# A change to a kernel

A Trainium2 kernel in raw Bass. Each change is traced through the code before it is run; then its result is given, and at the end why.

## The inputs

From the reference program:

~~~python
kernel_name = 'mk_cond_seq_d4_seqx_r8_6aba9f'
~~~

The reference program's inputs, by name, type and shape:

~~~text
x: float32 [2, 512, 128]
itok_B_0_15: int32 [2]
condB_theta: float32 [2]
condB_phi: float32 [2]
itok_B_34_63: int32 [2]
fside_Bx16xSxS_0: float32 [2, 16, 512, 512]
itok_B_6_14: int32 [2]
mask_Bx1xSxS_bk0: bool [2, 1, 512, 512]
L0_cond_down_W: float32 [32, 128]
L0_cond_down_b: float32 [32]
L0_cond_up_W: float32 [128, 32]
L0_cond_up_b: float32 [128]
L0_cond_expert_W: float32 [16, 32, 32]
L0_cond_expert_b: float32 [16, 32]
L0_cond_domain_emb: float32 [16, 32]
L0_cond_ln_gamma: float32 [128]
L0_cond_ln_beta: float32 [128]
L2_cond_W_ada: float32 [128, 256]
L2_cond_b_ada: float32 [256]
L2_cond_Wq: float32 [128, 128]
L2_cond_bq: float32 [128]
L2_cond_Wk: float32 [128, 128]
L2_cond_bk: float32 [128]
L2_cond_Wv: float32 [128, 128]
L2_cond_bv: float32 [128]
L2_cond_Wo: float32 [128, 128]
L2_cond_bo: float32 [128]
L2_cond_W1: float32 [128, 512]
L2_cond_b1: float32 [512]
L2_cond_W2: float32 [512, 128]
L2_cond_b2: float32 [128]
L2_cond_g2: float32 [128]
L2_cond_beta2: float32 [128]
L3_cond_ln_g: float32 [128]
L3_cond_ln_b: float32 [128]
L3_cond_subj_emb: float32 [32, 64]
L3_cond_hyp_w1: float32 [64, 128]
L3_cond_hyp_b1: float32 [128]
L3_cond_hyp_w2: float32 [128, 128]
L3_cond_hyp_b2: float32 [128]
L3_cond_sty_w1: float32 [128, 64]
L3_cond_sty_b1: float32 [64]
L3_cond_sty_w2: float32 [64, 256]
L3_cond_sty_b2: float32 [256]
L3_cond_router_w: float32 [128, 8]
L3_cond_exp_w1: float32 [8, 128, 512]
L3_cond_exp_b1: float32 [8, 512]
L3_cond_exp_w2: float32 [8, 512, 128]
L3_cond_exp_b2: float32 [8, 128]
~~~

## The kernel

This version passes the check below. Parts that the changes do not touch are left out, as marked.

~~~python
import math
from contextlib import ExitStack
import numpy as np
import concourse.bass as bass
from concourse import mybir
# ... lines 6 to 11 stand in the diff
AX_X = mybir.AxisListType.X
P = 128
B, S, D = 2, 512, 128
TOK = B * S
NT = TOK // P
QT = S // P
A = 32
E0 = 16
NH, DH = 16, 8
HG = 4
NG = B * NH // HG
FF = 512
FT = FF // P
NE = 8
# ... lines 26 to 29 left out
UNITS = NG * QT
RING = 6
# ... lines 32 to 37 left out
EARLY = (("ident", P), ("freq", 1), ("iota16", E0), ("row", 1), ("down", A))
LATE = (("w_ada", 2 * D), ("b_ada", 2), ("wq", D), ("wk", D), ("wv", D), ("wo", D), ("bq", 1), ("bk", 1),
        ("g2", 1), ("beta2", 1), ("ln_g", 1), ("ln_b", 1), ("router", NE), ("hyp_w2", D), ("hyp_b1", 1),
# ... lines 41 to 56 left out
def build(nc, x_t, early_d, late_d, pack32_d, up_d, pack64_d, rows_d, ids_d, ang_d, bias_d, mask_d,
          w1_d, w2_d, eb2_d, out_d):
    with ExitStack() as ctx:
        def sb(name, shape, dt=F32):
            return ctx.enter_context(nc.sbuf_tensor(name, shape, dt))
        def sem(name):
            return ctx.enter_context(nc.semaphore(name))
        def sems(name, n=B):
            return [sem(f"{name}{i}") for i in range(n)]
        bank = [ctx.enter_context(nc.psum_tensor(f"bank{i}", [P, 512], F32)) for i in range(8)]
        score_ps, turned_ps, ctx_ps, aux_ps = bank[0:4], bank[4:6], bank[6], bank[7]
        q_dram = nc.dram_tensor("q_parts", (B, PRODUCTS, D, S), BF16).ap()
        k_dram = nc.dram_tensor("k_parts", (B, PRODUCTS, D, S), BF16).ap()
# ... lines 70 to 73 left out
        rows = sb("rows", [P, width(ROWS)])
        up = sb("up", [A + 1, D])
        ids_i = sb("ids_i", [P, 6], I32)
        angles = sb("angles", [P, 4])
        eb2 = sb("eb2", [NE, D])
# ... lines 79 to 86 stand in the diff
        v_st = sb("v_st", [P, 2, QT, HG, 32])
        mask = sb("mask", [P, NT, S], U8)
        mask_bf = sb("mask_bf", [P, QT, S], BF16)
        diag_masked = sb("diag_masked", [P, P], BF16)
        ctx_t = sb("ctx_t", [P, NH // HG, S])
        row_max = sb("row_max", [P, RING * HG])
        all_masked = sb("all_masked", [P, 3, NT])
        xt = sb("xt", [P, TOK])
        xn = sb("xn", [P, NT, D])
        zn = sb("zn", [P, NT, D])
        stats = sb("stats", [P, NT, 6])
        moments = sb("moments", [P, NT, 2])
        rstd = sb("rstd", [P, NT])
        minus_half = sb("minus_half", [P, QT])
        small = sb("small", [P, 64])
        ctx_r = sb("ctx_r", [P, 2, NH])
        ctx_n = sb("ctx_n", [P, QT, D])
        ctx_nt = sb("ctx_nt", [P, S])
        h_t = sb("h_t", [P, S])
        ff_g = sb("ff_g", [P, 2, S])
# ... lines 107 to 122 stand in the diff
                 .rearrange("p (i n s) -> p i n s", i=2, n=PARTS) for b in range(B)]
        sel_prod = flat[0:A, 4096:4096 + B * A * E0].rearrange("p (b o e) -> p b o e", b=B, o=A)
        sel_w = flat[0:A, 5120:5120 + B * A].rearrange("p (b o) -> p b o", b=B)
        ad_h = flat[0:A, 6144:6144 + TOK]
        ad_e = flat[0:A + 1, 12288:12288 + TOK]
# ... lines 128 to 137 stand in the diff
                             "in_mask", "in_eb2"))
        bias_in = sems("bias_in", RING)
        experts_in = sems("experts_in", NE)
        stacks_out = sems("stacks_out")
        stack_in = sems("stack_in", NH // HG)
        dve_step, pool_step = sem("dve_step"), sem("pool_step")
        (ids_ready, trig_ready, sin_done, silu_exp_done, silu_ready, ada_done, ada_ready, sel_ready, down_done,
         gelu_ready, expert_done, expert_ready, up_done, ones_ready, rot_ready, swap_done) = (
            sem(n) for n in ("ids_ready", "trig_ready", "sin_done", "silu_exp_done", "silu_ready", "ada_done",
                             "ada_ready", "sel_ready", "down_done", "gelu_ready", "expert_done", "expert_ready",
                             "up_done", "ones_ready", "rot_ready", "swap_done"))
        var_ready, rstd_ready, norm_ready = sems("var_ready"), sems("rstd_ready"), sems("norm_ready")
        turned, affine_done = sems("turned"), sems("affine_done")
        qk_proj, qk_float, part_hi, rest_ready, part_mid, part_lo, v_proj, v_ready, v_pad, primed = (
            sem(n) for n in ("qk_proj", "qk_float", "part_hi", "rest_ready", "part_mid", "part_lo", "v_proj",
                             "v_ready", "v_pad", "primed"))
        seeded = sems("seeded", HG)
        (qk_done, sum_done, shift_done, tr_done, exp_done, v_staged, pv_done, ctx_copied, mask_bf_ready) = (
            sem(n) for n in ("qk_done", "sum_done", "shift_done", "tr_done", "exp_done", "v_staged", "pv_done",
                             "ctx_copied", "mask_bf_ready"))
        hyp_in, hyp_mm, abs_ready, softplus_exp, softplus_done, gam_ready = (
            sem(n) for n in ("hyp_in", "hyp_mm", "abs_ready", "softplus_exp", "softplus_done", "gam_ready"))
        (ctx_turned, ctx_scaled, ctx_back, ctx_back_copied, wo_done, ff1_done, ff_half, ff_ready,
         ff2_done, t_var, t_rstd, route_in, logits_done, logit_max, logit_exp, comb_ready, comb_turned, comb_t_ready,
         eb2_done, base_added) = (
            sems(n) for n in ("ctx_turned", "ctx_scaled", "ctx_back", "ctx_back_copied", "wo_done", "ff1_done",
# ... lines 164 to 171 stand in the diff
                eng.wait_ge(semaphore, value)
        def chained(eng, semaphore):
            count = [0]
            def link(instruction):
                count[0] += 1
# ... lines 177 to 179 left out
        def half(b):
            return slice(QT * b, QT * b + QT)
        def tokens(b):
            return slice(S * b, S * b + S)
        def seeded_by_vector(unit, j):
            if j == 2:
                return unit % 2 == 1 if unit < UNITS // B else 2 * unit >= FINISH_AT[TURN_H]
            return j == 0
        def seeded_by_tensor(unit, j):
            return j == 3 and unit >= UNITS // B
# ... lines 190 to 195 left out
        seT, hid1, hid2, hid3 = style[0:SE, 0:2], style[:, 2:4], style[:, 4:6], style[0:SE, 6:8]
        gam, bet, soft_a, soft_e, soft_l = (style[:, 8:10], style[:, 10:12], style[:, 12:14], style[:, 14:16],
                                            style[:, 16:18])
        @block.sync
        def _(sp):
            sp.dma_start(early[:, :], early_d).then_inc(in_early, 16)
            for b in range(B):
                sp.dma_start(xt[:, tokens(b)], x_t[:, tokens(b)]).then_inc(in_xt[b], 16)
            sp.dma_start(up[:, :], up_d).then_inc(in_up, 16)
            sp.dma_start(rows[:, :], rows_d.partition_broadcast(P)).then_inc(in_rows, 16)
            sp.dma_start(late[:, :], late_d).then_inc(in_late, 16)
            sp.dma_start(pack64[:, :], pack64_d).then_inc(in_p64, 16)
# ... lines 208 to 214 left out
            def write_parts(b):
                for level, arrived in enumerate((part_hi, part_mid, part_lo)):
                    for kind, dram in enumerate((q_dram, k_dram)):
                        sp.wait_ge(arrived, 2 * b + kind + 1)
# ... lines 219 to 221 left out
                        source = parts[b][:, kind, level:level + 1, :].to_broadcast([P, len(rows_of), S])
                        sp.dma_start(dest.rearrange("r d s -> d r s"), source).then_inc(stacks_out[b], 16)
            def load_stack(group):
                b, g = group // (NH // HG), group % (NH // HG)
                for stack, dram in ((q_st, q_dram), (k_st, k_dram)):
                    source = dram[b].rearrange("r (g h c t) s -> g h r c (t s)", g=NH // HG, h=2, c=DH)
                    for h in range(2):
                        sp.dma_start(stack[64 * h:64 * h + 64, g, :, :].rearrange("p t s -> p (t s)"),
                                     source[g, h]).then_inc(stack_in[g], 16)
            for u in range(RING):
                load_bias(u)
            sp.dma_start(eb2[:, :], eb2_d).then_inc(in_eb2, 16)
            write_parts(0)
            sp.wait_ge(stacks_out[0], 16 * 2 * PARTS)
# ... lines 236 to 240 left out
            sp.wait_ge(stacks_out[1], 16 * 2 * PARTS)
            for u in range(RING, UNITS):
                sp.wait_ge(tr_done, HG * (u - RING + 1))
                load_bias(u)
                group = (u + RING) // QT
                if (u + RING) % QT == 0 and NH // HG <= group < NG:
                    sp.wait_ge(qk_done, HG * QT * (group - NH // HG + 1))
# ... lines 248 to 258 stand in the diff
        def _(pool):
            link = chained(pool, pool_step)
            link(pool.memset(minus_half[:, :], -0.5))
            pool.memset(ad_e[A:A + 1, :], 1.0).then_inc(ones_ready, 1)
            pool.wait_ge(ones_ready, 1)
            pool.wait_ge(ids_ready, 1)
            pool.wait_ge(in_early, 16)
            link(pool.tensor_scalar(trig_x[:, 0:2], trig_x[:, 0:2], C["freq"], 0.0, ALU.mult, ALU.add))
            link(pool.tensor_scalar(trig_k, trig_x, 1 / (2 * math.pi), ROUND, ALU.mult, ALU.add))
            link(pool.tensor_scalar(trig_k, trig_k, ROUND, 0.0, ALU.subtract, ALU.add))
            for part in TWO_PI:
                link(pool.tensor_scalar(trig[:, 0:6], trig_k, -part, 0.0, ALU.mult, ALU.add))
                link(pool.tensor_tensor(trig_x, trig_x, trig[:, 0:6], ALU.add))
            link(pool.tensor_scalar(trig_x, trig_x, PI_BELOW, -PI_BELOW, ALU.min, ALU.max))
            link(pool.tensor_scalar(trig_k, trig_x, 0.0, 2.0, ALU.max, ALU.mult))
            link(pool.tensor_tensor(trig_k, trig_x, trig_k, ALU.subtract))
# ... lines 275 to 281 left out
            link(pool.tensor_scalar(neg_sin, trig[:, 2:6], -1.0, 0.0, ALU.mult, ALU.add))
# ... lines 283 to 303 left out
            def swap(b):
                pool.wait_ge(norm_ready[b], 1)
                z = zn[:, half(b), :].rearrange("p t (i e) -> p t i e", e=2)
                o = swapped[:, half(b), :].rearrange("p t (i e) -> p t i e", e=2)
                w = rot_b[:, b:b + 1, :].to_broadcast([P, QT, D]).rearrange("p t (i e) -> p t i e", e=2)
                for e in range(2):
                    last = pool.tensor_tensor(o[:, :, :, e], z[:, :, :, 1 - e], w[:, :, :, e], ALU.mult)
# ... lines 311 to 318 left out
            pool.tensor_scalar(diag_masked[:, :], ident, MASKED, 0.0, ALU.mult, ALU.add)
            pool.tensor_copy(mask_bf[:, :, :], mask[:, half(1), :]).then_inc(mask_bf_ready, 1)
            def shift(unit, j):
                slot, n = unit % RING, (unit % RING) * HG + j
                pool.wait_ge(sum_done, HG * unit + j + 1)
                pool.tensor_scalar(ring[:, slot, j, :], ring[:, slot, j, :], -1.0, row_max[:, n:n + 1],
                                   ALU.mult, ALU.add).then_inc(shift_done, 1)
            def finish(b, step):
                if step in (PROJECT, FF2):
                    inverse_root(b, 2 if step == PROJECT else 3)
                if step == TURN_H3:
                    pool.wait_ge(t_var[b], 1)
                    pool.tensor_tensor(t_coef[:, 0, b:b + 1], t_coef[:, 0, b:b + 1], minus_half[:, 0:1], ALU.pow
                                       ).then_inc(t_rstd[b], 1)
            for s in range(UNITS + LAG):
                for j in range(HG):
                    if s < UNITS:
# ... lines 336 to 343 stand in the diff
            act.dma_start(angles[:, :], ang_d.partition_broadcast(P)).then_inc(in_angles, 16)
            act.dma_start(pack32[:, :], pack32_d).then_inc(in_p32, 16)
            act.wait_ge(in_p32, 16)
            for b in range(B):
                act.wait_ge(down_done, b + 1)
                act.activation(ad_h[:, tokens(b)], bank[b][0:A, :], ACT.Gelu, bias=W32["down_b"]
# ... lines 350 to 354 left out
            def root(b, n):
                act.wait_ge(var_ready[b], n + 1)
                act.activation(rstd[:, half(b)], rstd[:, half(b)], ACT.Sqrt).then_inc(rstd_ready[b], 1)
# ... lines 358 to 360 left out
            ps = bank[6]
            act.wait_ge(hyp_mm, 1)
            act.activation(seT, ps[0:SE, 0:2], ACT.Copy).then_inc(hyp_in, 1)
            act.wait_ge(hyp_mm, 2)
            act.activation(hid1, ps[:, 2:4], ACT.Relu, bias=L["hyp_b1"]).then_inc(hyp_in, 1)
            act.wait_ge(hyp_mm, 3)
            act.activation(hid2, ps[:, 4:6], ACT.Identity, bias=L["hyp_b2"]).then_inc(hyp_in, 1)
            act.wait_ge(hyp_mm, 4)
            act.activation(hid3, ps[0:SE, 6:8], ACT.Relu, bias=W64["sty_b1"]).then_inc(hyp_in, 1)
            act.wait_ge(hyp_mm, 5)
            act.activation(gam, ps[:, 8:10], ACT.Identity, bias=L["sty_b2"][:, 0:1])
            act.activation(bet, ps[:, 10:12], ACT.Identity, bias=L["sty_b2"][:, 1:2]).then_inc(hyp_in, 1)
# ... lines 373 to 394 left out
            act.activation(soft_l, soft_e, ACT.Ln, bias=1.0).then_inc(softplus_done, 1)
# ... lines 396 to 403 left out
            def exp(unit, j):
                group, qt = unit // QT, unit % QT
                if qt == 0 and j == 0:
                    wait(act, pv_done, QT * (group - 1))
                if unit == QT and j == 0:
                    act.wait_ge(stacks_out[1], 16 * 2 * PARTS)
                act.wait_ge(tr_done, HG * unit + j + 1)
                act.activation(probs[:, group % 2, j, :, qt * P:(qt + 1) * P],
                               turned_ps[j % 2][:, :].rearrange("p (k q) -> p k q", k=QT),
                               ACT.Exp, scale=-1.0).then_inc(exp_done, 1)
            def copy_ctx(group):
                act.wait_ge(pv_done, QT * (group + 1))
                if group >= NG // B:
                    act.wait_ge(ctx_turned[0], 2)
                act.activation(ctx_t[:, group % (NG // B), :], ctx_ps[:, :], ACT.Copy).then_inc(ctx_copied, 1)
            def finish(b, step):
                if step == TURN_BACK:
                    act.wait_ge(ctx_back[b], 1)
                    wait(act, wo_done[0], b)
                    act.activation(ctx_nt[:, :], aux_ps[:, :], ACT.Copy).then_inc(ctx_back_copied[b], 1)
                if step in (TURN_H, TURN_H3):
                    scale, offset = (L["g2"], L["beta2"]) if step == TURN_H else (L["ln_g"], L["ln_b"])
                    act.wait_ge(turned[b], 2 if step == TURN_H else 3)
                    act.activation(h_t[:, :], aux_ps[:, :], ACT.Identity, bias=offset, scale=scale
                                   ).then_inc(affine_done[b], 1)
                if step in (FF1_0, FF1_1, FF1_2, FF1_3):
                    f = step - FF1_0
                    act.wait_ge(ff1_done[b], f + 1)
                    wait(act, ff_ready[b], f - 1)
                    act.activation(ff_g[:, f % 2, :], aux_ps[:, :], ACT.Tanh, bias=b1_tanh[:, f:f + 1], scale=0.851)
                    wait(act, ff2_done[0], b)
# ... lines 435 to 442 stand in the diff
            for s in range(UNITS + LAG):
                if s % QT == 1 and s >= 2 * QT:
                    copy_ctx(s // QT - 2)
                for j in range(HG):
                    if 1 <= s <= UNITS:
                        exp(s - 1, j)
                    if s + 1 < UNITS and not seeded_by_vector(s + 1, j) and not seeded_by_tensor(s + 1, j):
                        seed(s + 1, j)
                    if j % 2 and 2 * s + j // 2 - 1 in FINISH:
                        finish(0, FINISH[2 * s + j // 2 - 1])
                if s % QT == 2 and s // QT < NG:
                    group = s // QT
                    wait(act, pv_done, QT * (group - 1))
                    act.wait_ge(v_ready, group // (NG // B) + 1)
                    act.wait_ge(v_pad, 1)
                    act.activation(v_st[:, group % 2, :, :, 0:VW].rearrange("p k h c -> p (k h) c"),
# ... lines 459 to 478 stand in the diff
                for t in range(QT):
                    last = pe.transpose(dest[:, t * P:(t + 1) * P], zn[:, QT * b + t, :], ident)
                last.then_inc(turned[b], 1)
            pe.wait_ge(in_early, 16)
            for b in range(B):
                pe.wait_ge(in_xt[b], 16)
                pe.matmul(bank[b][0:A, :], C["down"], xt[:, tokens(b)], start=True, stop=True).then_inc(down_done, 1)
            for b in range(B):
                for t in range(QT):
                    at = (QT * b + t) * P
                    pe.matmul(bank[4 + b][:, t * P:(t + 1) * P], xt[:, at:at + P], ident, start=(t == 0), stop=False,
# ... lines 490 to 492 left out
            for b in range(B):
                pe.wait_ge(sel_ready, b + 1)
                pe.wait_ge(gelu_ready, b + 1)
                pe.matmul(bank[2 + b][0:A, :], sel_w[:, b, :], ad_h[:, tokens(b)], start=True, stop=True
                          ).then_inc(expert_done, 1)
                pe.wait_ge(expert_ready, b + 1)
                for t in range(QT):
                    at = (QT * b + t) * P
                    last = pe.matmul(bank[4 + b][:, t * P:(t + 1) * P], ad_e[:, at:at + P], up[:, :],
# ... lines 502 to 505 left out
            for i in range(2):
                last = pe.matmul(bank[7][:, 2 * i:2 * i + 2], L["w_ada"][:, i * D:(i + 1) * D], silu,
# ... lines 508 to 513 left out
            for i, (m, w, x) in enumerate(steps):
                pe.wait_ge(hyp_in, i + 1)
                pe.matmul(bank[6][0:m, 2 * i:2 * i + 2], w, x, start=True, stop=True).then_inc(hyp_mm, 1)
# ... lines 517 to 521 left out
            for b in range(B):
# ... lines 523 to 527 left out
                for w, ps in (("wq", bank[(2, 5)[b]]), ("wk", bank[(3, 6)[b]])):
                    pe.matmul(ps[:, :], L[w], xt[:, tokens(b)], start=True, stop=True).then_inc(qk_proj, 1)
# ... lines 530 to 555 left out
            def turn_scores(unit, j):
                pe.wait_ge(shift_done, HG * unit + j + 1)
                wait(pe, exp_done, HG * unit + j - 1)
# ... lines 559 to 561 left out
                last.then_inc(tr_done, 1)
            def values(group, k):
                if k == 0:
                    pe.wait_ge(exp_done, HG * QT * (group + 1))
                    pe.wait_ge(v_staged, group + 1)
                    wait(pe, ctx_copied, group)
# ... lines 568 to 570 left out
                last.then_inc(pv_done, 1)
            def finish(b, step):
                if step in (TURN_CTX0, TURN_CTX1):
                    part = step - TURN_CTX0
                    pe.wait_ge(ctx_copied, NG // B * (b + 1))
                    wait(pe, ctx_scaled[b], part)
                    wait(pe, base_added[0], b)
# ... lines 578 to 600 left out
                if step in (FF1_0, FF1_1, FF1_2, FF1_3):
                    f = step - FF1_0
                    pe.wait_ge(affine_done[b], 2)
                    wait(pe, ff_half[b], f)
                    pe.matmul(aux_ps[:, :], L["w1"][:, f * P:(f + 1) * P], h_t[:, :], start=True, stop=True
                              ).then_inc(ff1_done[b], 1)
                if step == FF2:
                    pe.wait_ge(ff_ready[b], FT)
# ... lines 609 to 613 left out
                if step == ROUTE:
                    pe.wait_ge(route_in[b], 1)
                    for t in range(QT):
                        last = pe.matmul(aux_ps[:, t * NE:(t + 1) * NE], h3_t[:, (QT * b + t) * P:(QT * b + t + 1) * P],
                                         L["router"], start=True, stop=True)
                    last.then_inc(logits_done[b], 1)
                if step == TURN_GATES:
                    pe.wait_ge(comb_ready[b], 1)
                    for t in range(QT):
                        last = pe.transpose(aux_ps[0:NE, t * P:(t + 1) * P], route[:, 11, QT * b + t, :], ident)
                    last.then_inc(comb_turned[b], 1)
                if step == GATED_BIAS:
                    pe.wait_ge(comb_t_ready[b], 1)
                    pe.wait_ge(in_eb2, 16)
                    for t in range(QT):
                        last = pe.matmul(aux_ps[:, t * P:(t + 1) * P], comb_t[:, (QT * b + t) * P:(QT * b + t + 1) * P],
# ... lines 630 to 633 left out
            for s in range(UNITS + LAG):
                for j in (0, 2):
                    if s < UNITS:
                        score(s, j)
                        score(s, j + 1)
                    if 1 <= s <= UNITS:
                        turn_scores(s - 1, j)
                        turn_scores(s - 1, j + 1)
                    if j == 2 and s >= LAG:
# ... lines 643 to 681 stand in the diff
            dve.wait_ge(in_ids, 16)
            link(dve.tensor_copy(id_f, ids_i[:, :]))
            dve.tensor_scalar(trig_x[:, 0:2], id_f[:, 2:4], 0.01, 4000.0, ALU.mult, ALU.mult)
            dve.wait_ge(in_angles, 16)
            dve.tensor_copy(trig_x[:, 2:6], angles[:, :]).then_inc(ids_ready, 1)
# ... lines 687 to 690 left out
            for b in range(B):
                link(dve.tensor_scalar(hot[:, b, :], C["iota16"][0:A, :], dom[0:A, b:b + 1], None, ALU.is_equal))
                link(dve.tensor_tensor(sel_prod[:, b, :, :],
                                       W32["expert_w"].rearrange("a (o e) -> a o e", e=E0),
                                       hot[:, b:b + 1, :].to_broadcast([A, A, E0]), ALU.mult))
                link(dve.tensor_reduce(sel_w[:, b, :], sel_prod[:, b, :, :], AX_X, ALU.add))
                link(dve.tensor_tensor(sel_w[:, b, :], sel_w[:, b, :], W32["eye"], ALU.subtract))
                dve.scalar_tensor_tensor(sel_w[:, b, :], sel_w[:, b, :], valid[0:A, b:b + 1], W32["eye"],
                                         ALU.mult, ALU.add).then_inc(sel_ready, 1)
                dve.tensor_tensor(hot_prod[:, 2 * b, :], W32["expert_b"], hot[:, b, :], ALU.mult)
                link(dve.tensor_tensor(hot_prod[:, 2 * b + 1, :], W32["emb"], hot[:, b, :], ALU.mult))
                link(dve.tensor_reduce(emb_b[:, 2 * b:2 * b + 2], hot_prod[:, 2 * b:2 * b + 2, :], AX_X, ALU.add))
                link(dve.scalar_tensor_tensor(emb_b[:, 2 * b:2 * b + 1], emb_b[:, 2 * b:2 * b + 1],
                                              valid[0:A, b:b + 1], emb_b[:, 2 * b + 1:2 * b + 2],
                                              ALU.mult, ALU.add))
            link(dve.tensor_scalar(wrap, id_f[:, 4:6], 0.0, float(SUBJ), ALU.is_lt, ALU.mult))
            link(dve.tensor_tensor(style_cmp, id_f[:, 4:6], wrap, ALU.add))
            link(dve.tensor_scalar(style_cmp, style_cmp, 0.0, float(SUBJ - 1), ALU.max, ALU.min))
            dve.tensor_scalar(style_hot, style_cmp, C["row"], None, ALU.is_equal).then_inc(hyp_in, 1)
# ... lines 710 to 731 left out
            def tiles_of(ps):
                return ps[:, :].rearrange("p (t d) -> p t d", t=QT)
# ... lines 734 to 746 left out
            def q_and_k(b):
                for kind, (bias, scale) in enumerate(((L["bq"], 1 / math.sqrt(DH)), (L["bk"], 1.0))):
                    dve.wait_ge(qk_proj, 2 * b + kind + 1)
                    dve.tensor_scalar(qk_f[b][:, 2 * kind, :], bank[((2, 3), (5, 6))[b][kind]][:, :], bias, scale,
                                      ALU.add, ALU.mult).then_inc(qk_float, 1)
            def split(b, level, arrived, done):
                for kind in range(2):
                    dve.wait_ge(arrived, 2 * b + kind + 1)
                    dest = parts[b][:, kind, 2, :] if level else qk_f[b][:, 2 * kind + 1, :]
                    dve.tensor_tensor(dest, qk_f[b][:, 2 * kind + level, :], parts[b][:, kind, level, :],
                                      ALU.subtract).then_inc(done, 1)
# ... lines 758 to 772 left out
            dve.tensor_tensor(silu, silu, trig[:, 0:2], ALU.mult).then_inc(silu_ready, 1)
# ... lines 774 to 789 left out
            dve.scalar_tensor_tensor(soft_a, gam, -1.0, gam, ALU.mult, ALU.max).then_inc(abs_ready, 1)
# ... lines 791 to 796 left out
            def seed(unit, j):
# ... lines 798 to 802 left out
                dve.tensor_scalar(score_ps[j][:, :], mask[:, unit // (NG // B * QT) * QT + unit % QT, :], MASKED, None,
                                  ALU.mult).then_inc(seeded[j], 1)
            def add_bias(unit, j):
                slot, n = unit % RING, (unit % RING) * HG + j
                if j == 0:
                    dve.wait_ge(bias_in[slot], 16 * (unit // RING + 1))
# ... lines 809 to 818 left out
            def top_two(b):
# ... lines 820 to 825 left out
                for i in range(2):
                    top, first = tok(b, 2 + i), tok(b, 4 + i)
# ... lines 828 to 840 left out
                dve.tensor_tensor(rt(b, 11), rt(b, 10), per_token(tok(b, 6)), ALU.mult).then_inc(comb_ready[b], 1)
            def finish(b, step):
                residual = xn[:, half(b), :]
                if step in (TURN_CTX0, TURN_CTX1):
                    part = step - TURN_CTX0
                    dve.wait_ge(ctx_turned[b], part + 1)
                    t0 = 2 * part
                    context = aux_ps[:, 0:2 * NH * VW].rearrange("p (h c) -> p h c", c=VW)
                    r = ctx_r[:, :, :].rearrange("p t h -> p (t h)")
                    link(dve.reciprocal(r, context[:, :, DH]))
                    link(dve.tensor_tensor(ctx_r[:, :, :], ctx_r[:, :, :],
                                           all_masked[:, 2, QT * b + t0:QT * b + t0 + 2].unsqueeze(2)
                                           .to_broadcast([P, 2, NH]), ALU.add))
                    link(dve.tensor_tensor(ctx_n[:, t0:t0 + 2, :].rearrange("p t (h c) -> p (t h) c", c=DH),
                                           context[:, :, 0:DH], r.unsqueeze(2).to_broadcast([P, 2 * NH, DH]),
                                           ALU.mult))
                    dve.tensor_copy(small[:, 54:55], ctx_r[:, 0, 0:1]).then_inc(ctx_scaled[b], 1)
                if step == PROJECT:
                    dve.wait_ge(wo_done[b], 1)
                    link(dve.tensor_tensor(residual, tiles_of(aux_ps), R["bo"].unsqueeze(1).to_broadcast([P, QT, D]),
                                           ALU.add))
                    moments_of(b, first=QT * b)
                if step == FF2:
                    dve.wait_ge(ff2_done[b], 1)
                    link(dve.tensor_tensor(residual, tiles_of(aux_ps), residual, ALU.add))
                    moments_of(b, first=QT * b)
                if step == ROUTE:
                    dve.wait_ge(logits_done[b], 1)
                    link(dve.tensor_reduce(tok(b, 0), logits, AX_X, ALU.max))
                    dve.tensor_tensor(rt(b, 0), logits, per_token(tok(b, 0)), ALU.subtract).then_inc(logit_max[b], 1)
                if step == TURN_GATES:
                    dve.wait_ge(comb_turned[b], 1)
                    dve.tensor_copy(comb_t[:, tokens(b)], aux_ps[0:NE, :]).then_inc(comb_t_ready[b], 1)
                if step == GATED_BIAS:
                    dve.wait_ge(eb2_done[b], 1)
                    dve.tensor_tensor(residual, tiles_of(aux_ps), residual, ALU.add).then_inc(base_added[b], 1)
            def settle(b, step):
                if step == PROJECT:
                    normalise(b, 2)
                if step in (FF1_0, FF1_1, FF1_2, FF1_3):
                    f = step - FF1_0
                    dve.wait_ge(ff_half[b], f + 1)
                    dve.scalar_tensor_tensor(ff_a[:, f, :], ff_g[:, f % 2, :], 1.0, ff_a[:, f, :],
                                             ALU.add, ALU.mult).then_inc(ff_ready[b], 1)
                if step == FF1_0:
                    dve.wait_ge(norm_ready[b], 3)
                    link(dve.tensor_tensor(xn[:, half(b), :], xn[:, half(b), :],
                                           R["b2"].unsqueeze(1).to_broadcast([P, QT, D]), ALU.add))
                if step == FF2:
                    normalise(b, 3)
                if step == TURN_H3:
                    dve.wait_ge(affine_done[b], 3)
                    link(dve.bn_stats(t_stats[:, b, :], h_t[:, :]))
                    link(dve.bn_aggr(t_mom[:, b, :], t_stats[:, b, :]))
                    dve.tensor_scalar(t_coef[:, 0, b:b + 1], t_mom[:, b, 1:2], 1e-8, None, ALU.add
                                      ).then_inc(t_var[b], 1)
                    dve.wait_ge(t_rstd[b], 1)
                    link(dve.tensor_tensor(t_coef[:, 1, b:b + 1], t_coef[:, 0, b:b + 1], gam[:, b:b + 1], ALU.mult))
                    link(dve.tensor_tensor(t_coef[:, 2, b:b + 1], t_coef[:, 1, b:b + 1], t_mom[:, b, 0:1], ALU.mult))
                    link(dve.tensor_tensor(t_coef[:, 3, b:b + 1], bet[:, b:b + 1], t_coef[:, 2, b:b + 1],
                                           ALU.subtract))
# ... lines 902 to 908 stand in the diff
                    if s < UNITS:
                        add_bias(s, j)
                        if j % 2 and s + 1 < UNITS and seeded_by_vector(s + 1, j - 1):
                            seed(s + 1, j - 1)
                    if j % 2 and 2 * s + j // 2 - 1 in FINISH:
# ... lines 914 to 919 stand in the diff
                    link(dve.tensor_scalar(all_masked[:, 1, :], all_masked[:, 0, :], -1.0, 1.0, ALU.mult, ALU.add))
                    link(dve.reciprocal(all_masked[:, 2, :], all_masked[:, 1, :]))
                    link(dve.tensor_scalar(all_masked[:, 2, :], all_masked[:, 2, :], 0.0, None, ALU.mult))
                    dve.wait_ge(softplus_done, 1)
                    link(dve.tensor_scalar(gam, gam, 0.0, 1e-8, ALU.max, ALU.add))
# ... lines 925 to 950 stand in the diff
    def arr(name):
        return np.ascontiguousarray(np.asarray(inputs[name]))
    def l0(name):
        return arr("L0_cond_" + name)
# ... lines 955 to 958 left out
    def pack(columns, parts):
        out = [parts[name].reshape(parts[name].shape[0], -1) for name, _ in columns]
        assert [p.shape[1] for p in out] == [n for _, n in columns]
# ... lines 962 to 964 left out
    half = D // 2
    freq = np.exp(np.arange(half, dtype=f32) * f32(-math.log(10000.0) / (half - 1)))
    early = pack(EARLY, {
        "ident": np.eye(P, dtype=f32), "freq": np.concatenate([freq, freq])[:, None],
        "iota16": np.tile(np.arange(E0, dtype=f32), (P, 1)), "row": np.arange(P, dtype=f32)[:, None],
# ... lines 970 to 1003 left out
~~~

## The check

Each version is built for the chip and then run in the instruction-level simulator with its race detector on. The run must end, and the outputs must be finite and agree with the reference within bounds. A version can fail by a data race, a semaphore race, a deadlock, NaN or inf, wrong values, a read of memory that it has not written, or a refusal by the build. The simulator fills memory that was never written with NaN and refuses most reads of bytes that still belong to an earlier tile.

## Change 1, to the kernel above

~~~diff
--- before.py
+++ after.py
@@ -6,6 +6,7 @@
 from concourse.alu_op_type import AluOpType as ALU
 F32 = mybir.dt.float32
 BF16 = mybir.dt.bfloat16
+F32R = mybir.dt.float32r
 I32 = mybir.dt.int32
 U8 = mybir.dt.uint8
 ACT = mybir.ActivationFunctionType
@@ -79,8 +80,6 @@
         C, L, W32, W64, R = (columns_of(early, EARLY), columns_of(late, LATE), columns_of(pack32, PACK32),
                              columns_of(pack64, PACK64), columns_of(rows, ROWS))
         ident = C["ident"]
-        ring = sb("ring", [P, RING, HG, S])
-        probs = sb("probs", [P, 2, HG, QT, S])
         q_st = sb("q_st", [P, NH // HG, 2, S], BF16)
         k_st = sb("k_st", [P, NH // HG, 2, S], BF16)
         v_all = sb("v_all", [P, NG, QT, HG, VW])
@@ -107,16 +106,33 @@
         ff_a = sb("ff_a", [P, FT, S])
         h3_t = sb("h3_t", [P, TOK])
         comb_t = ff_g[0:NE, :, :].rearrange("p a s -> p (a s)")
+        eight = sb("eight", [NE, NE])
         route = sb("route", [P, 12, NT, NE])
         token = sb("token", [P, 8, NT])
         hot = sb("hot", [A, B, E0])
         hot_prod = sb("hot_prod", [A, 4, E0])
-        style = sb("style", [P, 24])
+        style = sb("style", [P, 28])
         t_stats = sb("t_stats", [P, B, 6])
         t_mom = sb("t_mom", [P, B, 2])
         t_coef = sb("t_coef", [P, 4, B])
-        b1_tanh = sb("b1_tanh", [P, FT])
-        b1_half = sb("b1_half", [P, FT])
+        b1_tanh, b1_half = style[:, 20:24], style[:, 24:28]
+        with ExitStack() as scope:
+            def shared(name, shape, dt=F32):
+                return scope.enter_context(nc.sbuf_tensor(name, shape, dt))
+            probs = shared("probs", [P, 2, HG, QT, S])
+            ring = shared("ring", [P, RING, HG, S])
+        with ExitStack() as scope:
+            w_e = shared("w_e", [P, NE, 2, FF])
+            hid = shared("hid", [P, 2, FT, S])
+            w_hi = shared("w_hi", [P, NE, 2, FF])
+            hid_hi = shared("hid_hi", [P, 2, FT, S])
+            h3_parts = shared("h3_parts", [P, B, 2, S])
+            gate = shared("gate", [P, 2, S])
+            gates = shared("gates", [NE, 2, S])
+        with ExitStack() as scope:
+            w_rest = shared("w_rest", [P, NE, 2, FF])
+            hid_rest = shared("hid_rest", [P, 2, FT, S])
+        y_t = ctx_nt
         flat = probs[:, :, :, :, :].rearrange("p a h k s -> p (a h k s)")
         qk_f = [flat[:, 8192 * b:8192 * b + 2048].rearrange("p (n c) -> p n c", n=4) for b in range(B)]
         parts = [flat[:, 8192 * b + 2048:8192 * b + 3584].bitcast(BF16)
@@ -128,10 +144,8 @@
         rot_a, rot_b, rot_c = (flat[:, 13312 + 256 * i:13568 + 256 * i].rearrange("p (b d) -> p b d", b=B)
                                for i in range(3))
         swapped = flat[:, 14336:14336 + NT * D].rearrange("p (t d) -> p t d", t=NT)
-        w1_e = flat[:, 0:NE * FF].rearrange("p (e f) -> p e f", e=NE)
-        w2_e = flat[:, NE * FF:2 * NE * FF].rearrange("p (e f d) -> p e f d", e=NE, f=FT)
-        hid_e = ring[:, 0:4, :, :].rearrange("p (e u) h s -> p e (u h s)", e=2)[:, :, 0:FT * S].rearrange(
-            "p e (f s) -> p e f s", f=FT)
+        def rounded(ap):
+            return ap.bitcast(F32R)
         in_xt = sems("in_xt")
         in_early, in_ids, in_angles, in_p32, in_up, in_rows, in_late, in_p64, in_mask, in_eb2 = (
             sem(n) for n in ("in_early", "in_ids", "in_angles", "in_p32", "in_up", "in_rows", "in_late", "in_p64",
@@ -164,8 +178,13 @@
                               "ff_half", "ff_ready", "ff2_done", "t_var", "t_rstd", "route_in",
                               "logits_done", "logit_max", "logit_exp", "comb_ready", "comb_turned", "comb_t_ready",
                               "eb2_done", "base_added"))
-        up_e_done, hid_ready, down_e_done, acc_done, out_written = (
-            sem(n) for n in ("up_e_done", "hid_ready", "down_e_done", "acc_done", "out_written"))
+        gates_hi, gates_ready, h3_hi, h3_ready, y_copied, y_turned, y_added = (
+            sems(n) for n in ("gates_hi", "gates_ready", "h3_hi", "h3_ready", "y_copied", "y_turned",
+                              "y_added"))
+        (eight_ready, w_hi_ready, w_ready, gate_done, gate_copied, up_e_done, hid_gated, hid_hi_ready, hid_ready,
+         down_e_done, out_written) = (
+            sem(n) for n in ("eight_ready", "w_hi_ready", "w_ready", "gate_done", "gate_copied", "up_e_done",
+                             "hid_gated", "hid_hi_ready", "hid_ready", "down_e_done", "out_written"))
         block = ctx.enter_context(nc.Block())
         def wait(eng, semaphore, value):
             if value > 0:
@@ -248,11 +267,11 @@
                     load_stack(group)
             sp.wait_ge(pv_done, QT * (NG - 1))
             for e in range(NE):
-                sp.dma_start(w1_e[:, e, :], w1_d[e]).then_inc(experts_in[e], 16)
-                sp.dma_start(w2_e[:, e, :, :], w2_d[e].rearrange("(f p) d -> p f d", p=P)
-                             ).then_inc(experts_in[e], 16)
+                sp.dma_start(w_e[:, e, 0, :], w1_d[e]).then_inc(experts_in[e], 16)
+                sp.dma_start(w_e[:, e, 1, :].rearrange("p (f d) -> p f d", f=FT),
+                             w2_d[e].rearrange("(f p) d -> p f d", p=P)).then_inc(experts_in[e], 16)
             for b in range(B):
-                sp.wait_ge(acc_done, NE * (b + 1))
+                sp.wait_ge(y_added[b], 1)
                 sp.dma_start(out_d[b].rearrange("(t p) d -> p t d", p=P), xn[:, half(b), :]).then_inc(out_written, 16)
             sp.wait_ge(out_written, 32)
         @block.gpsimd
@@ -336,8 +355,18 @@
                         shift(s, j)
                     if j % 2 and 2 * s + j // 2 - 1 in FINISH:
                         finish(0, FINISH[2 * s + j // 2 - 1])
-            for step in STEPS:
-                finish(1, step)
+            def rests(e):
+                for layer in range(2):
+                    pool.wait_ge(w_hi_ready, 2 * e + layer + 1)
+                    pool.tensor_tensor(rounded(w_rest[:, e, layer, :]), w_e[:, e, layer, :], w_hi[:, e, layer, :],
+                                       ALU.subtract).then_inc(w_ready, 1)
+            rests(0)
+            rests(1)
+            for c in range(B * NE):
+                if c + 2 < NE:
+                    rests(c + 2)
+                for step in STEPS[2 * c:2 * c + 2]:
+                    finish(1, step)
         @block.scalar
         def _(act):
             act.dma_start(ids_i[:, :], ids_d.partition_broadcast(P)).then_inc(in_ids, 16)
@@ -435,8 +464,15 @@
                     act.activation(ff_a[:, f, :], aux_ps[:, :], ACT.Identity, bias=b1_half[:, f:f + 1], scale=0.5
                                    ).then_inc(ff_half[b], 1)
                 if step == ROUTE:
+                    act.wait_ge(route_in[b], 1)
+                    act.wait_ge(tr_done, HG * UNITS)
+                    act.activation(rounded(h3_parts[:, b, 0, :]), h3_t[:, tokens(b)], ACT.Copy).then_inc(h3_hi[b], 1)
                     act.wait_ge(logit_max[b], 1)
                     act.activation(route[:, 1, half(b), :], route[:, 0, half(b), :], ACT.Exp).then_inc(logit_exp[b], 1)
+                if step == TURN_GATES:
+                    act.wait_ge(comb_t_ready[b], 1)
+                    wait(act, gate_done, NE * b)
+                    act.activation(rounded(gates[:, 0, :]), comb_t[:, tokens(b)], ACT.Copy).then_inc(gates_hi[b], 1)
             for j in range(HG):
                 if not seeded_by_vector(0, j):
                     seed(0, j)
@@ -459,20 +495,40 @@
                                    v_all[:, group, :, :, :].rearrange("p k h c -> p (k h) c"),
                                    ACT.Copy).then_inc(v_staged, 1)
             copy_ctx(NG - 1)
+            def high_parts(e):
+                act.wait_ge(experts_in[e], 32)
+                act.wait_ge(pv_done, QT * NG)
+                for layer in range(2):
+                    act.activation(rounded(w_hi[:, e, layer, :]), w_e[:, e, layer, :], ACT.Copy
+                                   ).then_inc(w_hi_ready, 1)
+            def copy_gate(c):
+                act.wait_ge(gate_done, c + 1)
+                wait(act, hid_gated, (c - 1) * FT)
+                act.activation(gate[:, c % 2, :], bank[6][:, :], ACT.Copy).then_inc(gate_copied, 1)
             def hidden(c):
                 for f in range(FT):
-                    act.wait_ge(up_e_done, c * FT + f + 1)
-                    wait(act, down_e_done, c - 1)
-                    act.activation(hid_e[:, c % 2, f, :], bank[f][:, :], ACT.Relu,
-                                   bias=L["exp_b1"][:, (c % NE) * FT + f:(c % NE) * FT + f + 1]).then_inc(hid_ready, 1)
+                    act.wait_ge(hid_gated, c * FT + f + 1)
+                    act.activation(rounded(hid_hi[:, c % 2, f, :]), hid[:, c % 2, f, :], ACT.Relu
+                                   ).then_inc(hid_hi_ready, 1)
+            def copy_y(b):
+                act.wait_ge(down_e_done, NE * (b + 1))
+                wait(act, y_turned[0], b)
+                act.activation(y_t[:, :], bank[4 + b][:, :], ACT.Copy).then_inc(y_copied[b], 1)
+            high_parts(0)
             for step in STEPS[len(FINISH_AT):]:
                 finish(0, step)
-            hidden(0)
+            copy_gate(0)
             for c in range(B * NE):
+                if c + 1 < NE:
+                    high_parts(c + 1)
                 if c + 1 < B * NE:
-                    hidden(c + 1)
+                    copy_gate(c + 1)
+                hidden(c)
+                if c == NE:
+                    copy_y(0)
                 for step in STEPS[2 * c:2 * c + 2]:
                     finish(1, step)
+            copy_y(1)
         @block.tensor
         def _(pe):
             def turn(b, dest):
@@ -643,39 +699,60 @@
                         values((s - LAG) // QT, (s - LAG) % QT)
                     if 2 * s + j // 2 in FINISH:
                         finish(0, FINISH[2 * s + j // 2])
+            def product(out, w, w_rest, x, x_rest, first, last):
+                pe.matmul(out, rounded(w), rounded(x), start=first, stop=False)
+                pe.matmul(out, rounded(w_rest), rounded(x), start=False, stop=False)
+                return pe.matmul(out, rounded(w), rounded(x_rest), start=False, stop=last)
+            def spread_gates(c):
+                b, e = c // NE, c % NE
+                pe.wait_ge(gates_ready[b], 1)
+                pe.wait_ge(eight_ready, 1)
+                wait(pe, gate_copied, c)
+                row = rounded(eight[:, e:e + 1]).to_broadcast([NE, P])
+                pe.matmul(bank[6][:, :], row, rounded(gates[:, 0, :]), start=True, stop=False)
+                pe.matmul(bank[6][:, :], row, rounded(gates[:, 1, :]), start=False, stop=True).then_inc(gate_done, 1)
             def layer1(c):
                 b, e = c // NE, c % NE
-                pe.wait_ge(route_in[b], 1)
-                if b == 0:
-                    pe.wait_ge(experts_in[e], 32)
+                pe.wait_ge(h3_ready[b], 1)
+                pe.wait_ge(w_ready, 2 * e + 1)
                 if c == 0:
                     pe.wait_ge(sum_done, HG * UNITS)
                 for f in range(FT):
-                    wait(pe, hid_ready, (c - 1) * FT + f + 1)
-                    pe.matmul(bank[f][:, :], w1_e[:, e, f * P:(f + 1) * P], h3_t[:, tokens(b)],
-                              start=True, stop=True).then_inc(up_e_done, 1)
+                    wait(pe, hid_gated, (c - 1) * FT + f + 1)
+                    cols = slice(f * P, (f + 1) * P)
+                    product(bank[f][:, :], w_hi[:, e, 0, cols], w_rest[:, e, 0, cols], h3_parts[:, b, 0, :],
+                            h3_parts[:, b, 1, :], True, True).then_inc(up_e_done, 1)
             def layer2(c):
-                pe.wait_ge(hid_ready, (c + 1) * FT)
-                wait(pe, acc_done, c - 1)
+                b, e = c // NE, c % NE
+                pe.wait_ge(w_ready, 2 * e + 2)
+                for f in range(FT):
+                    pe.wait_ge(hid_ready, c * FT + f + 1)
+                    cols = slice(f * P, (f + 1) * P)
+                    last = product(bank[4 + b][:, :], w_hi[:, e, 1, cols], w_rest[:, e, 1, cols], hid_hi[:, c % 2, f, :],
+                                   hid_rest[:, c % 2, f, :], e == 0 and f == 0, e == NE - 1 and f == FT - 1)
+                last.then_inc(down_e_done, 1)
+            def turn_out(b):
+                pe.wait_ge(y_copied[b], 1)
                 for t in range(QT):
-                    for f in range(FT):
-                        last = pe.matmul(bank[4 + c % 2][:, t * P:(t + 1) * P],
-                                         hid_e[:, c % 2, f, t * P:(t + 1) * P], w2_e[:, c % NE, f, :],
-                                         start=(f == 0), stop=(f == FT - 1))
-                last.then_inc(down_e_done, 1)
+                    last = pe.transpose(bank[4 + b][:, t * P:(t + 1) * P], y_t[:, t * P:(t + 1) * P], ident)
+                last.then_inc(y_turned[b], 1)
             layer1(0)
             finish(0, TURN_GATES)
-            layer1(1)
+            spread_gates(0)
             finish(0, GATED_BIAS)
             pe.wait_ge(exp_done, HG * UNITS)
             for c in range(B * NE):
-                if 1 <= c < B * NE - 1:
+                if c + 1 < B * NE:
+                    spread_gates(c + 1)
                     layer1(c + 1)
+                if c == NE:
+                    turn_out(0)
                 for step in STEPS[2 * c:2 * c + 1]:
                     finish(1, step)
                 layer2(c)
                 for step in STEPS[2 * c + 1:2 * c + 2]:
                     finish(1, step)
+            turn_out(1)
         @block.vector
         def _(dve):
             link = chained(dve, dve_step)
@@ -902,7 +979,14 @@
                     dve.tensor_scalar(h3_t[:, tokens(b)], h_t[:, :], t_coef[:, 1, b:b + 1], t_coef[:, 3, b:b + 1],
                                       ALU.mult, ALU.add).then_inc(route_in[b], 1)
                 if step == ROUTE:
+                    dve.wait_ge(h3_hi[b], 1)
+                    dve.tensor_tensor(rounded(h3_parts[:, b, 1, :]), h3_t[:, tokens(b)], h3_parts[:, b, 0, :],
+                                      ALU.subtract).then_inc(h3_ready[b], 1)
                     top_two(b)
+                if step == TURN_GATES:
+                    dve.wait_ge(gates_hi[b], 1)
+                    dve.tensor_tensor(rounded(gates[:, 1, :]), comb_t[:, tokens(b)], gates[:, 0, :], ALU.subtract
+                                      ).then_inc(gates_ready[b], 1)
             seed(0, 0)
             for s in range(UNITS + LAG):
                 for j in range(HG):
@@ -914,6 +998,8 @@
                         finish(0, FINISH[2 * s + j // 2 - 1])
                     if j % 2 and 2 * s + j // 2 - 2 in FINISH:
                         settle(0, FINISH[2 * s + j // 2 - 2])
+                if s == NT + 1:
+                    dve.tensor_copy(rounded(eight[:, :]), ident[0:NE, 0:NE]).then_inc(eight_ready, 1)
                 if s < NT:
                     link(dve.tensor_reduce(all_masked[:, 0, s:s + 1], mask[:, s, :], AX_X, ALU.min))
                 if s == NT:
@@ -925,26 +1011,36 @@
                     link(dve.tensor_tensor(gam, gam, soft_l, ALU.add))
             for step in STEPS[len(FINISH_AT):]:
                 finish(0, step)
-            def add_expert(c):
-                b, e = c // NE, c % NE
-                dve.wait_ge(down_e_done, c + 1)
-                if e == 0:
-                    dve.wait_ge(base_added[b], 1)
-                else:
-                    dve.wait_ge(acc_done, c)
-                for t in range(QT):
-                    last = dve.scalar_tensor_tensor(
-                        xn[:, QT * b + t, :], bank[4 + c % 2][:, t * P:(t + 1) * P],
-                        route[:, 11, QT * b + t, e:e + 1], xn[:, QT * b + t, :], ALU.mult, ALU.add)
-                last.then_inc(acc_done, 1)
+                settle(0, step)
+            def gated(c, f):
+                dve.wait_ge(up_e_done, c * FT + f + 1)
+                if f == 0:
+                    dve.wait_ge(gate_copied, c + 1)
+                    wait(dve, down_e_done, c - 1)
+                dve.scalar_tensor_tensor(hid[:, c % 2, f, :], bank[f][:, :],
+                                         L["exp_b1"][:, (c % NE) * FT + f:(c % NE) * FT + f + 1],
+                                         gate[:, c % 2, :], ALU.add, ALU.mult).then_inc(hid_gated, 1)
+            def rest(c, f):
+                dve.wait_ge(hid_hi_ready, c * FT + f + 1)
+                dve.scalar_tensor_tensor(rounded(hid_rest[:, c % 2, f, :]), hid[:, c % 2, f, :], 0.0,
+                                         hid_hi[:, c % 2, f, :], ALU.max, ALU.subtract).then_inc(hid_ready, 1)
+            def add_y(b):
+                dve.wait_ge(base_added[b], 1)
+                dve.wait_ge(y_turned[b], 1)
+                dve.tensor_tensor(xn[:, half(b), :], tiles_of(bank[4 + b]), xn[:, half(b), :], ALU.add
+                                  ).then_inc(y_added[b], 1)
             for c in range(B * NE):
-                for step in STEPS[2 * c:2 * c + 1]:
+                gated(c, 0)
+                for f in range(1, FT):
+                    gated(c, f)
+                    rest(c, f - 1)
+                rest(c, FT - 1)
+                if c == NE:
+                    add_y(0)
+                for step in STEPS[2 * c:2 * c + 2]:
                     finish(1, step)
                     settle(1, step)
-                add_expert(c)
-                for step in STEPS[2 * c + 1:2 * c + 2]:
-                    finish(1, step)
-                    settle(1, step)
+            add_y(1)
 def kernel(**inputs):
     import concourse.bacc as bacc
     from concourse.bass_utils import run_bass_kernel_spmd
~~~

### Trace

1. The diff in order.
 - F32R is added.
 - probs and ring move into a scope. Two later scopes reuse their bytes: w_e, hid, w_hi, hid_hi, h3_parts, gate, gates; then w_rest, hid_rest.
 - style grows to 28 columns and holds b1_tanh and b1_half. `eight` is new. y_t is ctx_nt.
 - Semaphores: gates_hi, gates_ready, h3_hi, h3_ready, y_*, eight_ready, w_hi_ready, w_ready, gate_done, gate_copied, hid_gated, hid_hi_ready. acc_done goes.
 - Sync: weights load into w_e; the output waits y_added.
 - Pool: `rests(e)` is interleaved with batch 1 steps.
 - Scalar: `high_parts`, `copy_gate`, `hidden`, `copy_y`; new work in ROUTE and TURN_GATES.
 - Tensor: three-product matmuls in banks 0-5, gates in bank 6, `turn_out`.
 - Vector: `gated`, `rest`, `add_y`; new work in settle for ROUTE and TURN_GATES.

2. Overlay sizes per partition. probs is 65536 B and ring 49152 B, 114688 in all. The second scope is 32768 + 16384 + 32768 + 16384 + 8192 + 4096 + 4096 = 114688, so it fits exactly. With stack order w_e is at 0, hid at 32768, w_hi at 49152, hid_hi at 81920, h3_parts at 98304, gate at 106496, gates at 110592. The third scope puts w_rest on w_e and hid_rest on hid: same element positions, subtracted in place.

3. Does the w_e load hit live probs? w_e is exactly the group-parity-0 half. `sp.wait_ge(pv_done, QT * (NG - 1))` waits for 28, so group 6 has been consumed; group 7 uses the other half. Closed.

4. Does w_hi hit live bytes? It covers part of probs parity 1 and ring slots 0 and 1. `act.wait_ge(pv_done, QT * NG)` waits for 32; that follows the last exp, hence the last ring transposes. Closed.

5. h3_parts lies on ring slot 4. `act.wait_ge(tr_done, HG * UNITS)` waits for 128, after every transpose of the ring. For batch 0 this wait may sit inside the unit loop; PE needs exp_done 126 for its last transpose, so ROUTE must come at s ≥ 32 on Scalar. FINISH_AT is left out, so this place gives no verdict.

6. Is w_rest read under its own name before it is written? layer1 waits `w_ready, 2 * e + 1` and layer2 waits `2 * e + 2`; Pool's rounded writes precede both. Operands for the float32r matmuls are written through `rounded`: w_hi, w_rest, h3_parts, hid_hi, hid_rest, gates, eight. No gap found.

7. Bank 6 and gates. spread_gates(c) waits gate_copied c, so each overwrite follows the copy. gates for batch 1 waits gate_done 8. gate[c % 2] is rewritten after hid_gated (c-1)*4, meaning gated(c-2) has read it. hid[c % 2] waits down_e_done c-1, so layer2(c-2) has finished. These counts agree.

8. The new cross-engine waits need their program orders set side by side. Scalar runs high_parts(0) first, then in trip c: `high_parts(c + 1)`, copy_gate(c+1), hidden(c), finish(1, STEPS[2c:2c+2]). Pool runs rests(0), rests(1), then in trip c: `rests(c + 2)`, then `finish(1, step)` for the same two steps. Pool therefore needs parts one expert further on than Scalar has made in the same trip: rests(c+2) is fed by Scalar's trip c+1.

9. First trips. Pool before trip 0: rests(1) needs w_hi_ready 4, which Scalar's trip 0 gives. Pool trip 0: rests(2) needs 6, from Scalar's trip 1. Scalar's trip 0 holds the first two steps, TURN_CTX0 and TURN_CTX1, for which Scalar's finish has no work. It moves on.

10. Step numbers. The names in the code, in dataflow order, are TURN_CTX0, TURN_CTX1, TURN_BACK, PROJECT, TURN_H, FF1_0 to FF1_3, FF2, TURN_H3, ROUTE, TURN_GATES, GATED_BIAS: 0 to 13. The definition itself is left out. Trip 1 holds TURN_BACK and PROJECT: Pool's inverse_root for PROJECT follows rests(3), which needs Scalar's trip 2. Scalar's trip 1 needs nothing from that root, so it reaches trip 2. Trip 4 holds FF1_3 and FF2: Pool's root follows rests(6), and Scalar's trip 4 has no FF2 work, so high_parts(6) at trip 5 is reached.

11. Trip 5 holds TURN_H3 (10) and ROUTE (11). Pool: c + 2 = 7 < 8, so rests(7) comes first; its first wait is `pool.wait_ge(w_hi_ready, 2 * e + layer + 1)` = 15. Scalar through trip 5 has issued high_parts(0) to high_parts(6), which is 14 increments. The fifteenth comes from high_parts(7) at the head of Scalar's trip 6.

12. Can Scalar reach trip 6? Its trip 5 ends with finish(1, ROUTE), whose new first line is `act.wait_ge(route_in[b], 1)` with b = 1. route_in[1] is raised by Vector in settle(1, TURN_H3), after `dve.wait_ge(t_rstd[b], 1)`. t_rstd[1] is raised only by Pool's finish(1, TURN_H3), which sits behind rests(7) on Pool's own queue. The circle closes: Scalar ROUTE, Vector, Pool TURN_H3, Pool rests(7), Scalar high_parts(7). The older `act.wait_ge(logit_max[b], 1)` in the same step depends on route_in through PE, so it would stop there too.

13. Does the finding hang on the assumed numbering? If the list were shifted by one, FF2 and TURN_H3 would share a trip. Scalar's TURN_H3 waits `turned[b]` 3, which needs the normalisation after FF2, whose root Pool runs behind rests(c+2). The same circle appears for any trip up to c = 5. A shift of two or more would be needed to push both pairs past c = 5, and 14 names leave no sign of that.

14. Remaining places. copy_y(0) at Scalar trip 8 needs down_e_done 8, given by layer2(7). turn_out(0) comes before layer2(8) and after y_copied. add_y(0) waits y_turned[0] and base_added[0]. These close, but lie after the stop.

15. Weighing: the overlays and gate counts hold on the printed lines; the position of batch 0's ROUTE is unseen. The circle in steps 11 and 12 is fixed by program order and exact counts (14 against 15), so it is met on every schedule. The forecast is that Pool, Scalar and Vector block for ever in trip 5, with PE following.

Verdict before the run: it deadlocks (chance of passing: 6 in 100).

### Result

The version deadlocked.

~~~text
DeadlockException: Deadlock detected!
simulate(): machine quiescent with 36 timeline(s) still parked — deadlock:
  core 0 I-1247: parked on SemWait { wait: SyncWait { sync_type: semaphore, id: 212, ant_name: Some("route_in1"), wait_mode: sem_ge_imm, wait_value: Some(1), wait_reg: None }, receive_overhead_ns: 4 }
  core 0 I-199: parked on SemWait { wait: SyncWait { sync_type: semaphore, id: 241, ant_name: Some("y_added0"), wait_mode: sem_ge_imm, wait_value: Some(1), wait_reg: None }, receive_overhead_ns: 0 }
  core 0 I-3088: parked on SemWait { wait: SyncWait { sync_type: semaphore, id: 212, ant_name: Some("route_in1"), wait_mode: sem_ge_imm, wait_value: Some(1), wait_reg: None }, receive_overhead_ns: 29 }
  core 0 I-4406: parked on SemWait { wait: SyncWait { sync_type: semaphore, id: 210, ant_name: Some("t_rstd1"), wait_mode: sem_ge_imm, wait_value: Some(1), wait_reg: None }, receive_overhead_ns: 7 }
[cut]
~~~

## Trying a fix

Steps 11 and 12 found this circle. The message's I-1247 and I-3088 wait for route_in1, and I-4406 waits for t_rstd1, the value Pool owes; the cut hides Pool's own wait. A repair must run Pool's TURN_H3 before rests(7), as `rests(c + 2)` after the steps does for every trip.

~~~diff
--- before.py
+++ after.py
@@ -364,8 +364,8 @@
             rests(1)
             for c in range(B * NE):
+                for step in STEPS[2 * c:2 * c + 2]:
+                    finish(1, step)
                 if c + 2 < NE:
                     rests(c + 2)
-                for step in STEPS[2 * c:2 * c + 2]:
-                    finish(1, step)
         @block.scalar
         def _(act):
~~~

Pool's steps of trip c now follow only rests(c + 1), fed by high_parts(c + 1) at the head of Scalar's trip c. PE needs rests(c + 1) for layer1(c + 1) in trip c, after Pool's steps of trip c - 1, so no new circle shows. No count or byte changes. The second batch's gates, turn_out and add_y have not run yet; a race or a rounding error there is the remaining risk. Chance of passing: 85 in 100.

The patched version passed the check.

The pass confirms that moving Pool's two steps ahead of `rests(c + 2)` opens the circle, and that nothing it hid fails this check; no chip ran it. It cures the fault and gives up Pool's freedom to prepare expert c + 2 before the steps of trip c. The try's "A repair must run Pool's TURN_H3 before rests(7)" is false: Scalar could issue `high_parts(7)` ahead of ROUTE in its trip 5.

## Why change 1 failed

The deciding rule is queue order: an engine meets the waits of its queue in program order, so a wait at the head of a trip also holds back every increment behind it. Before the change, Pool's closing loop held the batch 1 steps alone, and the weights reached Tensor through `experts_in`, which no Pool step fed. A chip would hang too, since the Trainium skill's page on debugging hangs names unsatisfiable semaphore waits as a cause (not run).

The trace in hindsight. The forecast was right, and steps 11 and 12 decided it. Steps 10 to 13 rested on a STEPS order whose definition is left out; the parked waits on `route_in1` and `t_rstd1` agree with that numbering. Step 5 left the position of batch 0's ROUTE open. Those same waits belong to batch 1, so that place did not stop the run, and the patched version passed with it unchanged.

To carry over. When a change splits a producer loop and a consumer loop over two engines and interleaves other steps, write down for each trip the count the consumer waits for before its steps and the count the producer has issued before its own; any step of the producer in that trip that depends on the consumer's later work closes a circle if the producer is behind.
